# A change to a kernel

A Trainium2 kernel in raw Bass. Each change is traced through the code before it is run; then its result is given, and at the end why.

## The inputs

The reference program's inputs, by name, type and shape:

~~~text
L0_attn_x: float32 [2, 1024, 256]
L0_attn_Wq: float32 [256, 2048]
L0_attn_Wk: float32 [256, 512]
L0_attn_Wv: float32 [256, 512]
L0_attn_Wo: float32 [2048, 256]
L0_attn_head_scale: float32 [1, 16, 1, 1]
L0_ffn_gamma: float32 [256]
L0_ffn_beta: float32 [256]
L0_ffn_mu: float32 [256, 16, 128]
L0_ffn_scale: float32 [1]
L0_ffn_W1: float32 [16, 256, 64]
L0_ffn_b1: float32 [16, 64]
L0_ffn_W2: float32 [16, 64, 256]
L0_ffn_b2: float32 [16, 256]
~~~

## The kernel

This version passes the check below. Parts that the changes do not touch are left out, as marked.

~~~python
from collections import Counter
from contextlib import ExitStack
import concourse.bass as bass
import numpy as np
from concourse import mybir
F32 = mybir.dt.float32
F32R = mybir.dt.float32r
BF16 = mybir.dt.bfloat16
ALU = mybir.AluOpType
ACT = mybir.ActivationFunctionType
AX_X = mybir.AxisListType.X
P = 128
BANK = 512
# ... lines 14 to 16 left out
PARTS = ((0, 0), (0, 1), (1, 0))
def plan_attention(sequences, heads, groups):
    plan, deferred, later = [], [], []
# ... lines 20 to 22 left out
    def settle():
        plan.extend(deferred)
        deferred[:] = later
        later.clear()
    def weights(who, n):
        plan.append((f"load_q{n % 2}" if who == "q" else f"load_{who}", n))
        if who == "k":
            plan.append(("scale_k", n))
        plan.extend([("weights_hi", who, n), ("weights_lo", who, n)])
    def out_weights(H):
        plan.extend([(kind, H) for kind in ("load_o", "scale_out", "out_hi", "out_lo")])
    def rope(who, n):
        plan.append(("project", who, n))
        deferred.extend([(kind, who, n) for kind in ("take", "swap", "times_cos", "times_sin", "rope_add")])
    def split_rope(who, n):
        plan.extend([("rope_hi", who, n), ("rope_lo", who, n)])
    def top(H, i):
        plan.extend([("scores", H, i), ("max", H, i)])
        deferred.append(("exp", H, i))
    def weigh(H, w, p):
        plan.append(("weigh", H, w, p))
        if p == w:
            deferred.extend([("invert", H, w), ("mixed_hi", H, w), ("mixed_lo", H, w)])
    def output(H, w):
# ... lines 47 to 70 stand in the diff
            i = H - 4
            if n == 0:
                plan.extend([("mu_squares", i), ("mu_fold", i)])
            if n == 3:
                plan.extend([("mu_sums", i), ("mu_taken", i)])
        if H == 12 and n == 0:
            plan.append(("mu_norms",))
        if H == 12 and n == 3:
            plan.append(("mu_inv",))
# ... lines 80 to 102 left out
        if 7 <= r < 7 + pairs:
            j = r - 7
            if n == 0:
                plan.append(("row_unit", j))
            if n == 3:
                plan.extend([("turn_unit", j), ("unit_hi", j), ("unit_lo", j)])
    for step, (H, w, p) in enumerate(flow):
        n = step % len(tiles)
# ... lines 111 to 127 stand in the diff
            for i in {4: (0, 1), 5: (2,), 6: (3,), 7: (4,), 8: (5,)}.get(n, ()):
                top(H + 1, i)
        if n == 5 and group_ahead:
            if place == 1:
                rope("k", G + 1)
            if place == 2:
# ... lines 134 to 140 stand in the diff
            split_rope("k", G + 1)
        if H == 1 and n in (7, 9) and sequences > 1:
            turn_x(1, (n - 7) // 2)
        if step >= 2:
            weigh(*flow[step - 2])
        if n == 3 and H:
            output(H - 1, 3)
# ... lines 148 to 159 left out
def attend(shared, gamma_d, beta_d, row_scale_d, nc, y_sb, slot_vectors, mu_loaded, mu_d, x_d, wq_d, wk_d, wv_d, wo_d, head_scale_d, cos_d, sin_d, ident_d, hidden_d):
    B, N, D = x_d.shape
    DH = P
    HEADS = wq_d.shape[1] // DH
    GROUPS = wk_d.shape[1] // DH
    SHARE = HEADS // GROUPS
    TILES = N // P
    KT = D // P
    SCALE = DH ** -0.5
    PAIR = 2 * P
    assert TILES == 8 and KT == 2 and B == 2 and HEADS == 16
    E, S = mu_d.shape[1:]
    plan = plan_attention(B, HEADS, GROUPS)
    kinds, at = {}, {}
    for item in plan:
        at[item] = kinds.get(item[0], 0)
        kinds[item[0]] = at[item] + 1
    def count(kind, *which):
# ... lines 178 to 184 stand in the diff
    for item in plan:
        if item[0] == "scores" or item[0] in BANKS:
            n = banks_of(item)
            place = (place + n - 1) // n * n % 4
# ... lines 189 to 199 left out
    with ExitStack() as ctx:
        def sb(name, shape, dt=F32):
            return ctx.enter_context(nc.sbuf_tensor(name, shape, dt))
        def psum(name, shape, dt=F32):
            return ctx.enter_context(nc.psum_tensor(name, shape, dt))
        def sem(name):
            return ctx.enter_context(nc.semaphore(name))
        xT = (shared["xT"], sb("xT_1", [P, 2, KT, N], F32R))
        rows, units, ident, gamma, beta = (
            shared[name] for name in ("rows", "units", "ident", "gamma", "beta"))
        norms, inv_mu, ffn_scale = (shared[name] for name in ("norms", "inv_mu", "scale"))
# ... lines 211 to 219 stand in the diff
        rotated = sb("rotated", [P, N])
        cos_part = sb("cos_part", [P, 2, N])
        raw_k = sb("raw_k", [P, KT, DH])
        raw_v = sb("raw_v", [P, KT, DH])
        raw_q = sb("raw_q", [P, 2, KT, DH])
        raw_o = sb("raw_o", [P, D])
        wk_sb = sb("wk_sb", [P, 2, KT, DH], F32R)
# ... lines 227 to 235 stand in the diff
        row_sum = sb("row_sum", [P, 2, TILES])
        inv_sum = sb("inv_sum", [P, 2, TILES])
        bn = sb("bn", [P, 2, 6])
        mean_var = sb("mean_var", [P, TILES, 2])
# ... lines 240 to 246 left out
        row_factor = sb("row_factor", [P, TILES])
        ring = psum("ring", [P, 4 * BANK])
        turned = psum("turned", [P, 2, BANK])
# ... lines 250 to 257 stand in the diff
                engine.wait_ge(done[kind], count(kind, *which))
        def ring_cols(item, start, width):
            lo = ring_at[item] * BANK + start
            return ring[:, lo:lo + width]
        def sequence(who, n):
            return n // (HEADS if who == "q" else GROUPS)
        def columns(who, n):
            first = n % (HEADS if who == "q" else GROUPS) * DH
# ... lines 266 to 274 left out
        x_rows = x_d.rearrange("b (t p) d -> b p t d", p=P)
        wq_cols = wq_d.rearrange("(t c) n -> c t n", c=P)
        wk_cols = wk_d.rearrange("(t c) n -> c t n", c=P)
        wv_cols = wv_d.rearrange("(t c) n -> c t n", c=P)
        wo_rows = wo_d.rearrange("(h d) n -> d h n", d=DH)
# ... lines 280 to 289 stand in the diff
                    sp.dma_start(raw_k[:, :, :], wk_cols[:, :, columns("k", n)]).then_inc(done[kind], 16)
                if kind == "load_v":
                    (n,) = which
                    wait_stage(sp, "weights_lo", "v", n - 1)
                    sp.dma_start(raw_v[:, :, :], wv_cols[:, :, columns("v", n)]).then_inc(done[kind], 16)
                if kind in ("load_q0", "load_q1"):
                    (n,) = which
                    wait_stage(sp, "weights_lo", "q", n - 2)
                    sp.dma_start(raw_q[:, n % 2], wq_cols[:, :, columns("q", n)]).then_inc(done[kind], 16)
                if kind == "swap":
# ... lines 300 to 305 stand in the diff
                    (H,) = which
                    wait_stage(sp, "out_lo", H - 1)
                    sp.dma_start(raw_o[:, :], wo_rows[:, H % HEADS, :]).then_inc(done[kind], 16)
                if kind == "turn_exps" and tuple(which) == (2, 0, 0):
                    sp.dma_start(slot_vectors[:, :, :], mu_d.rearrange("(c p) e s -> p c (e s)", p=P)).then_inc(mu_loaded, 16)
                    sp.dma_start(gamma[:, :], gamma_d.rearrange("(a d) -> a d", a=1).broadcast_to([P, D])).then_inc(row_consts_loaded, 16)
                    sp.dma_start(beta[:, :], beta_d.rearrange("(a d) -> a d", a=1).broadcast_to([P, D])).then_inc(row_consts_loaded, 16)
# ... lines 313 to 327 stand in the diff
                        pe.wait_ge(done["add_output"], count("add_output", *which))
                    if kind == "mu_sums":
                        pe.wait_ge(done["mu_taken"], count("mu_taken", *which))
                    if kind == "turn_unit":
                        pe.wait_ge(done["unit_lo"], count("unit_lo", *which))
            for item in plan:
                kind, *which = item
                if kind == "mu_sums":
                    (i,) = which
                    pe.wait_ge(done["mu_fold"], i + 1)
                    pe.wait_ge(unit_ready, 2)
# ... lines 339 to 342 left out
                if kind == "turn_unit":
# ... lines 344 to 346 left out
                    for t in range(2):
                        for c in range(KT):
                            last = nc.tensor.transpose(ring_cols(item, (2 * c + t) * P, P), units[:, t, c * P:(c + 1) * P], ident[:, :])
                    last.then_inc(done[kind], 1)
                if kind == "turn_x":
                    b, c = which
                    pe.wait_ge(x_loaded[b], 16)
                    free_ring(item)
# ... lines 355 to 360 stand in the diff
                    b = sequence(who, n)
                    pe.wait_ge(done["weights_lo"], count("weights_lo", who, n))
                    pe.wait_ge(done["xT_lo"], count("xT_lo", b, KT - 1))
                    free_ring(item)
                    passes = [(c, a, m) for c in range(KT) for a, m in PARTS]
                    for half in range(N // BANK):
                        for k, (c, a, m) in enumerate(passes):
                            last = nc.tensor.matmul(ring_cols(item, half * BANK, BANK), w[:, a, c, :],
# ... lines 369 to 371 left out
                if kind == "turn_v":
                    (G,) = which
                    pe.wait_ge(done["take"], count("take", "v", G))
                    free_ring(item)
                    for t in range(TILES):
                        last = nc.tensor.transpose(ring_cols(item, t * P, P), taken[:, t * P:(t + 1) * P], ident[:, :])
                    last.then_inc(done[kind], 1)
# ... lines 379 to 405 stand in the diff
                    for k, (i, j) in enumerate(blocks):
                        last = nc.tensor.transpose(bank[:, k * P:(k + 1) * P], exps[w][:, i, j * P:(j + 1) * P], ident[:, :])
                    last.then_inc(done[kind], 1)
# ... lines 409 to 429 stand in the diff
                    window = window_at[H, w]
                    pe.wait_ge(done["mixed_lo"], window + 1)
                    pe.wait_ge(done["out_lo"], count("out_lo", H))
                    free_ring(item)
                    for t in range(2):
                        for k, (a, m) in enumerate(PARTS):
                            last = nc.tensor.matmul(ring_cols(item, t * D, D), mixed[:, window % 2, a, t * P:(t + 1) * P],
                                                    wo_sb[:, H % 2, m, :], start=k == 0, stop=k == 2)
# ... lines 438 to 447 stand in the diff
                    act.wait_ge(mu_loaded, 16)
                    if i:
                        act.wait_ge(done["mu_sums"], i)
# ... lines 451 to 460 left out
                if kind == "row_centre":
                    (j,) = which
                    act.wait_ge(done["row_inv_2"], 1)
                    for t in (2 * j, 2 * j + 1):
                        last = nc.scalar.activation(rows[:, t, :], row_of(t), ACT.Identity, bias=row_off_12[:, t:t + 1],
                                                    scale=row_inv_12[:, t:t + 1])
                    last.then_inc(done[kind], 1)
                if kind == "row_normal":
                    (j,) = which
                    act.wait_ge(done["row_centre"], j + 1)
                    for t in (2 * j, 2 * j + 1):
                        nc.scalar.activation(row_of(t), row_of(t), ACT.Identity, bias=row_off_1[:, t:t + 1],
                                             scale=row_inv_1[:, t:t + 1]).then_inc(normal_done, 1)
                if kind == "row_squares":
# ... lines 475 to 478 left out
                    for t in range(2):
                        last = nc.scalar.activation(units[:, t, :], rows[:, 2 * j + t, :], ACT.Square,
                                                    accum_out=row_sq[:, 2 * j + t:2 * j + t + 1])
# ... lines 482 to 485 left out
                if kind == "row_unit":
                    (j,) = which
                    act.wait_ge(done["row_scale"], 1)
                    if j:
                        act.wait_ge(done["turn_unit"], j)
# ... lines 491 to 493 left out
                if kind == "unit_hi":
                    (j,) = which
                    act.wait_ge(done["turn_unit"], j + 1)
                    act.wait_ge(done["project"], max(count(*item) for item in plan if item[0] == "project" and not sequence(*item[1:])))
# ... lines 498 to 500 left out
                if kind == "xT_hi":
                    b, c = which
                    act.wait_ge(done["turn_x"], count("turn_x", b, c))
                    nc.scalar.activation(xT[b][:, 0, c, :], ring_cols(("turn_x", b, c), 0, N), ACT.Copy).then_inc(done[kind], 1)
                if kind == "take":
                    who, n = which
                    act.wait_ge(done["project"], count("project", who, n))
                    earlier = takes.index((who, n)) - 1
                    if earlier >= 0:
                        if takes[earlier][0] == "v":
                            act.wait_ge(done["turn_v"], count("turn_v", takes[earlier][1]))
                        else:
# ... lines 513 to 523 stand in the diff
                    act.wait_ge(done["rope_add"], count("rope_add", who, n))
                    wait_stage(act, "scores", SHARE * (n - 1) - 1 if who == "k" else n - QUERIES, TILES - 1)
                    nc.scalar.activation(dst[:, 0, :], cos_part[:, ropes.index((who, n)) % 2, :], ACT.Copy).then_inc(done[kind], 1)
                if kind == "exp":
                    H, i = which
                    w = i // 2
                    act.wait_ge(done["max"], count("max", H, i))
# ... lines 531 to 545 stand in the diff
                    act.wait_ge(done["weigh"], count("weigh", H, w, w))
                    if window >= 2:
                        act.wait_ge(done["output"], window - 1)
# ... lines 549 to 557 stand in the diff
                steps[0] += 1
            def settle():
                dve.wait_ge(dve_step, steps[0])
            def variances():
                return mean_var[:, :, 1:2].rearrange("p t a -> p (t a)")
            for kind, *which in plan:
                if kind == "mu_taken":
                    (i,) = which
                    dve.wait_ge(done["mu_sums"], i + 1)
                    nc.vector.tensor_copy(norms[:, 2 * i:2 * i + 2], ring_cols(("mu_sums", i), 0, 2)).then_inc(done[kind], 1)
# ... lines 568 to 572 left out
                if kind == "row_stats":
                    (t,) = which
                    dve.wait_ge(done["add_output"], count("add_output", HEADS - 1, 3))
# ... lines 576 to 578 left out
                if kind == "row_vary":
                    settle()
                    nc.vector.tensor_scalar(row_std[:, :], variances(), LN_EPS, None, ALU.add).then_inc(done[kind], 1)
                if kind == "row_inv_1":
# ... lines 583 to 589 left out
                    nc.vector.tensor_scalar(row_std[:, :], row_inv_2[:, :], LN_EPS, None, ALU.add).then_inc(done[kind], 1)
                if kind == "row_inv_2":
# ... lines 592 to 598 left out
                    nc.vector.tensor_tensor(row_off_12[:, :], row_off_1[:, :], row_inv_2[:, :], ALU.mult).then_inc(done[kind], 1)
                if kind == "row_scale":
# ... lines 601 to 606 left out
                    nc.vector.tensor_scalar(row_factor[:, :], row_factor[:, :], ffn_scale[:, 0:1], None, ALU.mult).then_inc(done[kind], 1)
                if kind == "unit_lo":
                    (j,) = which
                    dve.wait_ge(done["unit_hi"], j + 1)
                    cols = slice(2 * j * P, 2 * (j + 1) * P)
                    nc.vector.tensor_tensor(xT[0][:, 1, :, cols], ring_cols(("turn_unit", j), 0, BANK).rearrange("p (c n) -> p c n", c=KT),
                                            xT[0][:, 0, :, cols].bitcast(F32), ALU.subtract).then_inc(done[kind], 1)
                if kind == "xT_lo":
                    b, c = which
# ... lines 616 to 638 stand in the diff
                    wait_stage(dve, "add_output", H - 2, w)
                    nc.vector.reciprocal(inv_sum[:, H % 2, 2 * w:2 * w + 2], row_sum[:, H % 2, 2 * w:2 * w + 2]).then_inc(done[kind], 1)
                if kind == "mixed_lo":
                    H, w = which
                    window = window_at[H, w]
                    dve.wait_ge(done["mixed_hi"], window + 1)
                    nc.vector.tensor_tensor(mixed[:, window % 2, 1, :], mix[:, window % 2, 0:PAIR],
                                            mixed[:, window % 2, 0, :].bitcast(F32), ALU.subtract).then_inc(done[kind], 1)
                if kind == "add_output":
                    H, w = which
                    dve.wait_ge(done["output"], count("output", H, w))
# ... lines 650 to 654 left out
                        last = nc.vector.scalar_tensor_tensor(y_row, ring_cols(("output", H, w), t * D, D), inv_sum[:, H % 2, i:i + 1],
                                                              y_row, ALU.mult, ALU.add)
                    last.then_inc(done[kind], 1)
        @block.gpsimd
        def _(pool):
            nc.gpsimd.memset(unit[:, 0:1], 1.0).then_inc(unit_ready, 1)
            nc.gpsimd.memset(unit[:, 1:2], SCALE).then_inc(unit_ready, 1)
            pool.wait_ge(unit_ready, 2)
            one, score_scale = unit[:, 0:1], unit[:, 1:2]
            for kind, *which in plan:
                if kind == "mu_fold":
                    (i,) = which
                    pool.wait_ge(done["mu_squares"], i + 1)
                    nc.gpsimd.tensor_tensor(units[:, 0, :], units[:, 0, :], units[:, 1, :], ALU.add).then_inc(done[kind], 1)
# ... lines 669 to 676 left out
                if kind == "scale_k":
                    (n,) = which
                    pool.wait_ge(done["load_k"], 16 * count("load_k", n))
                    nc.gpsimd.tensor_tensor(raw_k[:, :, :], raw_k[:, :, :], column(score_scale, raw_k), ALU.mult).then_inc(done[kind], 1)
                if kind in ("weights_hi", "weights_lo"):
                    who, n = which
                    source = {"q": raw_q[:, n % 2], "k": raw_k[:, :, :], "v": raw_v[:, :, :]}[who]
                    w = {"q": wq_sb[:, n % 2], "k": wk_sb, "v": wv_sb}[who]
                if kind == "weights_hi":
                    if who == "k":
                        pool.wait_ge(done["scale_k"], count("scale_k", n))
                    elif who == "v":
# ... lines 689 to 695 stand in the diff
                    nc.gpsimd.tensor_tensor(w[:, 1], source, w[:, 0].bitcast(F32), ALU.subtract).then_inc(done[kind], 1)
# ... lines 697 to 703 stand in the diff
                    (H,) = which
                    pool.wait_ge(done["scale_out"], count("scale_out", H))
                    wait_stage(pool, "output", H - 2, 3)
                    nc.gpsimd.tensor_tensor(wo_sb[:, H % 2, 0], raw_o[:, :], one.broadcast_to([P, D]), ALU.mult).then_inc(done[kind], 1)
                if kind == "out_lo":
                    (H,) = which
                    pool.wait_ge(done["out_hi"], count("out_hi", H))
                    nc.gpsimd.tensor_tensor(wo_sb[:, H % 2, 1], raw_o[:, :], wo_sb[:, H % 2, 0].bitcast(F32), ALU.subtract
                                            ).then_inc(done[kind], 1)
                if kind in ("times_cos", "times_sin", "rope_add", "rope_lo"):
                    who, n = which
                    order = ropes.index((who, n))
# ... lines 716 to 724 stand in the diff
                    nc.gpsimd.tensor_tensor(rotated[:, :], rotated[:, :], sin_sb[:, :], ALU.mult).then_inc(done[kind], 1)
                if kind == "rope_add":
                    pool.wait_ge(done["times_cos"], count("times_cos", who, n))
                    pool.wait_ge(done["times_sin"], count("times_sin", who, n))
                    nc.gpsimd.tensor_tensor(part, part, rotated[:, :], ALU.add).then_inc(done[kind], 1)
                if kind == "rope_lo":
                    dst = kT[:, n % 2] if who == "k" else qT[:, n % QUERIES]
                    pool.wait_ge(done["rope_hi"], count("rope_hi", who, n))
                    nc.gpsimd.tensor_tensor(dst[:, 1, :], part, dst[:, 0, :].bitcast(F32), ALU.subtract).then_inc(done[kind], 1)
def plan_experts(sequences, experts, tiles):
    plan = []
# ... lines 736 to 743 left out
    def output(v, pair):
# ... lines 745 to 751 left out
    def weigh(v, k):
# ... lines 753 to 837 left out
def soft_experts(nc, y_sb, raw_mu, mu_loaded, gamma_d, beta_d, mu_d, scale_d, w1_d, b1_d, w2_d, b2_d, ident_d, out_d):
    B, N, D = out_d.shape
    _, E, S = mu_d.shape
# ... lines 841 to 848 left out
def experts(nc, shared, y_sb, raw_mu, mu_loaded, mu_d, w1_d, b1_d, w2_d, b2_d, out_d):
    B, N, D = out_d.shape
    _, E, S = mu_d.shape
    H = w1_d.shape[2]
    TILES = N // P
    KT = D // P
    ES = E * S
    UNIT = 4
# ... lines 857 to 860 left out
    plan = plan_experts(B, E, TILES)
    kinds, at = {}, {}
    for item in plan:
        at[item] = kinds.get(item[0], 0)
        kinds[item[0]] = at[item] + 1
    def count(kind, *which):
        return at[(kind, *which)] + 1
# ... lines 868 to 873 left out
    with ExitStack() as ctx:
        def sb(name, shape, dt=F32):
            return ctx.enter_context(nc.sbuf_tensor(f"ffn_{name}", shape, dt))
        def psum(name, shape, dt=F32):
            return ctx.enter_context(nc.psum_tensor(f"ffn_{name}", shape, dt))
        def sem(name):
            return ctx.enter_context(nc.semaphore(f"ffn_{name}"))
        mu = sb("mu", [P, 2, KT, ES], F32R)
        ident, gamma, beta, scale, inv_mu = (shared[name] for name in ("ident", "gamma", "beta", "scale", "inv_mu"))
# ... lines 883 to 886 left out
        weights = sb("weights", [P, 2, UNIT, N], F32R)
# ... lines 888 to 892 left out
        hidden = sb("hidden_h", [P, UNIT, S])
# ... lines 894 to 911 left out
        neg_max = sb("neg_max2", [P, 2])
# ... lines 913 to 918 left out
        turned = psum("turned2", [P, 2, BANK])
        small = psum("small", [P, 2, BANK])
        spread_ps = psum("spread", [P, 2, BANK])
        done = {kind: sem(f"{kind}_done") for kind in kinds}
        consts_loaded, w1_loaded, w2_loaded, bias_ones_ready, slot_ones_ready = (
            sem("consts2_loaded"), sem("w1_loaded"), sem("w2_loaded"), sem("bias_ones_ready"), sem("slot_ones_ready"))
        dve_step, stored, normal_done = sem("dve_step2"), sem("stored"), sem("later_normal_done")
# ... lines 926 to 943 left out
        def _(sp):
            sp.dma_start(b1_sb[:, :], b1_d.rearrange("e h -> h e"), allow_slow_non_contiguous=True).then_inc(consts_loaded, 16)
            def load_weights(v):
                e = v % PER * UNIT
                if v:
                    sp.wait_ge(done["hidden"], v)
                for c in range(KT):
                    sp.dma_start(w1_sb[:, c], w1_d[e:e + UNIT, c * P:(c + 1) * P, :].rearrange("e p h -> p e h")).then_inc(w1_loaded, 16)
# ... lines 952 to 968 left out
        def _(pe):
            passes = [(c, a, m) for c in range(KT) for a, m in PARTS]
# ... lines 971 to 982 left out
            def free_turned(item):
                n = turned_at[item]
                if n >= 2:
# ... lines 986 to 992 left out
                    if kind == "wide":
                        first, half = which
                        widened = "widened_b" if half else "widened_a"
                        pe.wait_ge(done[widened], first + 1)
            for item in plan:
# ... lines 998 to 1024 left out
                if kind == "turn":
                    g, half = which
# ... lines 1027 to 1070 left out
                if kind == "peaks":
                    v, half = which
# ... lines 1073 to 1078 left out
                if kind == "wide":
                    v, half = which
# ... lines 1081 to 1103 left out
        def _(act):
            for item in plan:
# ... lines 1106 to 1118 left out
                if kind == "centre":
                    b, j = which
                    act.wait_ge(done["offsets"], 1)
                    for t in (2 * j, 2 * j + 1):
                        nc.scalar.activation(rows[b][:, t, :], flat(y_row(b, t)), ACT.Identity, bias=offset_12[:, b, t:t + 1],
                                             scale=inv_12[:, b, t:t + 1]).then_inc(done[kind], 1)
                    for t in (2 * j, 2 * j + 1):
                        if t == 2 * j:
                            act.wait_ge(done[kind], 2 * count(kind, *which))
                        nc.scalar.activation(flat(y_row(b, t)), flat(y_row(b, t)), ACT.Identity, bias=offset_1[:, b, t:t + 1],
                                             scale=inv_1[:, b, t:t + 1]).then_inc(normal_done, 1)
                if kind == "later_unit":
# ... lines 1131 to 1134 left out
                    for t in range(2):
                        last = nc.scalar.activation(units_at(b, j)[:, t, :], rows_at(b, j)[:, t, :], ACT.Copy,
                                                    scale=row_scale[:, b, 2 * j + t:2 * j + t + 1])
                    last.then_inc(done[kind], 1)
                if kind == "squares":
# ... lines 1140 to 1143 left out
                    for t in range(2):
                        last = nc.scalar.activation(units_at(b, j)[:, t, :], rows_at(b, j)[:, t, :], ACT.Square,
                                                    accum_out=squared[:, b, 2 * j + t:2 * j + t + 1])
# ... lines 1147 to 1158 left out
                if kind == "exp":
# ... lines 1160 to 1165 left out
                    nc.scalar.activation(exps[:, :], ring[:, :], ACT.Exp, bias=neg_max[:, g % 2:g % 2 + 1],
                                         scale=inv_mu[:, g % E:g % E + 1], accum_out=total[:, g % 2:g % 2 + 1]).then_inc(done[kind], 1)
# ... lines 1168 to 1178 left out
                if kind == "gelu":
# ... lines 1180 to 1184 left out
                    for k in range(UNIT):
                        e = v % PER * UNIT + k
                        last = nc.scalar.activation(hidden[0:H, k, :], small_at_item(("hidden", v))[0:H, k * S:(k + 1) * S], ACT.Gelu,
                                                    bias=b1_sb[:, e:e + 1])
# ... lines 1189 to 1210 left out
        def _(dve):
            steps = [0]
            def step(instruction):
                instruction.then_inc(dve_step, 1)
                steps[0] += 1
            def settle():
                dve.wait_ge(dve_step, steps[0])
# ... lines 1218 to 1226 left out
            for item in plan:
# ... lines 1228 to 1269 left out
                if kind == "unit_lo":
                    b, j = which
                    dve.wait_ge(done["unit_hi"], count("unit_hi", b, j))
                    cols = slice(j * 2 * P, (j + 1) * 2 * P)
                    nc.vector.tensor_tensor(rowsT[:, 1, :, cols], turned_at_item(("turn_unit", b, j)).rearrange("p (c n) -> p c n", c=KT),
                                            rowsT[:, 0, :, cols].bitcast(F32), ALU.subtract).then_inc(done[kind], 1)
# ... lines 1276 to 1295 left out
                if kind == "turned":
                    g, half = which
# ... lines 1298 to 1329 left out
                    nc.vector.tensor_tensor(slots[:, 1, ks, 0:D], small_at_item(("output", v, pair)).rearrange("p (k d) -> p k d", k=2),
                                            slots[:, 0, ks, 0:D].bitcast(F32), ALU.subtract).then_inc(done[kind], 1)
                if kind == "peak":
                    v, half = which
# ... lines 1334 to 1394 left out
                if kind == "normal_3":
                    b, half = which
# ... lines 1397 to 1444 left out
def program(nc, x, wq, wk, wv, wo, head_scale, gamma, beta, mu, scale, w1, b1, w2, b2, cos, sin, ident, hidden, out):
    B, N, D = x.shape
    with (nc.sbuf_tensor("y_sb", [P, B * N // P, D], F32) as y_sb,
          nc.sbuf_tensor("exps_and_mu", [P, D // P, mu.shape[1] * mu.shape[2]], F32) as exps, nc.semaphore("mu_loaded") as mu_loaded):
        attention(nc, y_sb, exps, mu_loaded, mu, x, wq, wk, wv, wo, head_scale, cos, sin, ident, hidden)
        soft_experts(nc, y_sb, exps, mu_loaded, gamma, beta, mu, scale, w1, b1, w2, b2, ident, out)
def kernel(**inputs):
# ... lines 1452 to 1457 left out
    for name in _INS:
        a = _np.ascontiguousarray(inputs[name])
        arrays[f"in_{name}_dram"] = a
        args.append(nc.dram_tensor(f"in_{name}_dram", a.shape, _mybir.dt.from_np(a.dtype), kind="ExternalInput").ap())
    for name, a in constants(1024, 128).items():
        arrays[f"{name}_dram"] = a
        args.append(nc.dram_tensor(f"{name}_dram", a.shape, _mybir.dt.from_np(a.dtype), kind="ExternalInput").ap())
    for i, (shape, dtype) in enumerate(_OUTS):
        dt = _mybir.dt.from_np(_np.dtype(dtype))
        args.append(nc.dram_tensor(f"out_{i}_dram", shape, dt, kind="ExternalOutput").ap())
# ... lines 1468 to 1471 left out
~~~

## The check

Each version is built for the chip and then run in the instruction-level simulator with its race detector on. The run must end, and the outputs must be finite and agree with the reference within bounds. A version can fail by a data race, a semaphore race, a deadlock, NaN or inf, wrong values, a read of memory that it has not written, or a refusal by the build. The simulator fills memory that was never written with NaN and refuses most reads of bytes that still belong to an earlier tile.

## Change 1, to the kernel above

~~~diff
--- before.py
+++ after.py
@@ -47,24 +47,32 @@
         plan.extend([("output", H, w), ("add_output", H, w)])
     def turn_x(b, c):
         plan.extend([("turn_x", b, c), ("xT_hi", b, c), ("xT_lo", b, c)])
-    for who, n in (("v", 0), ("k", 0), ("q", 0), ("q", 1)):
-        weights(who, n)
+    weights("k", 0)
+    weights("q", 0)
+    plan.append(("load_tables",))
+    weights("v", 0)
+    weights("q", 1)
     turn_x(0, 0)
     turn_x(0, 1)
-    for who in ("k", "q"):
-        rope(who, 0)
-        settle()
-    plan.extend([("project", "v", 0), ("take", "v", 0), ("turn_v", 0), ("v_hi", 0), ("v_lo", 0)])
-    split_rope("k", 0)
-    split_rope("q", 0)
+    def pieces(half):
+        for who in ("k", "q"):
+            plan.extend([(kind, who, half) for kind in ("near", "far", "join", "part_hi")])
+        plan.extend([("part_lo", who, half) for who in ("k", "q")])
+    plan.extend([("first", "k", 0), ("first", "q", 0), ("project", "v", 0), ("first", "k", 1), ("first", "q", 1)])
+    pieces(0)
+    plan.append(("take", "v", 0))
+    for i in range(2):
+        plan.extend([("scores", 0, i), ("max", 0, i), ("exp", 0, i)])
+    pieces(1)
+    plan.append(("turn_v", 0))
     rope("q", 1)
+    plan.extend([("v_copy", 0)])
+    weights("q", 2)
+    out_weights(0)
     settle()
-    out_weights(0)
-    for i in range(6):
+    for i in range(2, 6):
         top(0, i)
         settle()
-    split_rope("q", 1)
-    weights("q", 2)
     def early(H, n):
         pairs, first = 4, heads
         if 4 <= H < 12:
@@ -111,17 +119,21 @@
         following, ahead = H + 1 < total, H + 2 < total
         G, place = H // share, H % share
         group_ahead = G + 1 < sequences * groups
-        if n == 0:
+        if n == (0 if H else 4):
             if H + 3 < total:
                 weights("q", H + 3)
             if group_ahead and place in (0, 1):
                 weights("kv"[place], G + 1)
         if n == 4 and following:
             out_weights(H + 1)
-        plan.extend([("turn_exps", H, w, p), ("exps_hi", H, w, p), ("exps_lo", H, w, p)])
+        if H == 0 and n == 2 and sequences > 1:
+            plan.append(("load_x", 1))
+        plan.extend([("turn_exps", H, w, p), ("copy_a" if step % 2 == 0 else "copy_b", H, w, p)])
         settle()
         if n in (0, 2):
             top(H, 6 + n // 2)
+        if H == 0 and n == 1:
+            split_rope("q", 1)
         if n == 1 and ahead:
             rope("q", H + 2)
         if following:
@@ -134,7 +146,7 @@
                 plan.append(("project", "v", G + 1))
                 deferred.append(("take", "v", G + 1))
         if n == 9 and group_ahead and place == 2:
-            plan.extend([("turn_v", G + 1), ("v_hi", G + 1), ("v_lo", G + 1)])
+            plan.extend([("turn_v", G + 1), ("v_copy", G + 1)])
         if n == 7 and ahead:
             split_rope("q", H + 2)
         if n == 1 and group_ahead and place == 2:
@@ -178,7 +190,7 @@
         return at[(kind, *which)] + 1
     HELD = 3
     QUERIES = 2
-    BANKS = {"turn_x": 2, "mu_sums": 1, "turn_unit": 1, "project": 2, "turn_v": 2, "output": 1}
+    BANKS = {"turn_x": 2, "mu_sums": 1, "turn_unit": 1, "first": 1, "project": 2, "turn_v": 2, "output": 1}
     def banks_of(item):
         return (2 if item[2] >= 4 else 1) if item[0] == "scores" else BANKS[item[0]]
     ring_at, ring_before, held, place = {}, {}, {}, 0
@@ -211,9 +223,9 @@
         qT = sb("qT", [P, QUERIES, 2, N], F32R)
         kT = sb("kT", [P, 2, 2, N], F32R)
         taken = sb("taken", [P, N])
-        v_sb = sb("v_sb", [P, 2, 2, N], F32R)
+        v_sb = sb("v_sb", [P, 2, N])
         exps = [sb(f"exps{w}", [P, 2, (w + 1) * PAIR]) for w in range(4)]
-        exp_parts = sb("exp_parts", [P, HELD, 2, BANK], F32R)
+        exps_turned = sb("exps_turned", [P, HELD, BANK])
         mixed = sb("mixed", [P, 2, 2, PAIR], F32R)
         cos_sb = sb("cos_sb", [P, N])
         sin_sb = sb("sin_sb", [P, N])
@@ -227,9 +239,7 @@
         wv_sb = sb("wv_sb", [P, 2, KT, DH], F32R)
         wq_sb = sb("wq_sb", [P, 2, 2, KT, DH], F32R)
         wo_sb = sb("wo_sb", [P, 2, 2, D], F32R)
-        ident_b = sb("ident_b", [P, P], BF16)
-        hidden = sb("hidden", [P, P])
-        hidden_b = sb("hidden_b", [P, P], BF16)
+        hidden = sb("hidden", [P, N])
         head_scale = sb("head_scale", [P, HEADS])
         unit = sb("unit", [P, 2])
         neg_max = sb("neg_max", [P, 2, TILES])
@@ -250,8 +260,8 @@
         mix = psum("mix", [P, 2, BANK])
         done = {kind: sem(f"{kind}_done") for kind in kinds}
         row_consts_loaded, dve_step, normal_done = sem("row_consts_loaded"), sem("dve_step"), sem("normalised")
-        consts_loaded, tables_loaded, consts_ready, unit_ready = (
-            sem("consts_loaded"), sem("tables_loaded"), sem("consts_ready"), sem("unit_ready"))
+        ident_loaded, hidden_loaded, consts_ready, unit_ready, head_scale_loaded = (
+            sem("ident_loaded"), sem("hidden_loaded"), sem("consts_ready"), sem("unit_ready"), sem("head_scale_loaded"))
         x_loaded = [sem(f"x{b}_loaded") for b in range(B)]
         def wait_stage(engine, kind, *which):
             if (kind, *which) in at:
@@ -280,10 +290,15 @@
         block = ctx.enter_context(nc.Block())
         @block.sync
         def _(sp):
+            sp.dma_start(ident[:, :], ident_d).then_inc(ident_loaded, 16)
             sp.dma_start(y_sb[:, 0:TILES, :], x_rows[0]).then_inc(x_loaded[0], 16)
-            sp.dma_start(ident[:, :], ident_d).then_inc(consts_loaded, 16)
-            sp.dma_start(hidden[:, :], hidden_d).then_inc(consts_loaded, 16)
             for kind, *which in plan:
+                if kind == "load_tables":
+                    sp.dma_start(cos_sb[:, :], cos_d).then_inc(done[kind], 16)
+                    sp.dma_start(sin_sb[:, :], sin_d).then_inc(done[kind], 16)
+                if kind == "load_x":
+                    (b,) = which
+                    sp.dma_start(y_sb[:, b * TILES:(b + 1) * TILES, :], x_rows[b]).then_inc(x_loaded[b], 16)
                 if kind == "load_k":
                     (n,) = which
                     wait_stage(sp, "weights_lo", "k", n - 1)
@@ -300,6 +315,8 @@
                     sp.wait_ge(done["take"], count("take", *which))
                     if count(kind, *which) > 1:
                         sp.wait_ge(done["rope_add"], count(kind, *which) - 1)
+                    else:
+                        sp.wait_ge(done["join"], 4)
                     sp.dma_start(rotated[0:64, :], taken[64:128, :]).then_inc(done[kind], 16)
                     sp.dma_start(rotated[64:128, :], taken[0:64, :]).then_inc(done[kind], 16)
                 if kind == "load_o":
@@ -313,15 +330,17 @@
                     sp.dma_start(ffn_scale[:, :], row_scale_d.rearrange("(a d) -> a d", a=1).broadcast_to([P, 1])).then_inc(row_consts_loaded, 16)
         @block.tensor
         def _(pe):
-            pe.wait_ge(consts_ready, 2)
+            pe.wait_ge(ident_loaded, 16)
             def free_ring(item):
                 for kind, *which in ring_before[item]:
                     if kind == "turn_x":
                         pe.wait_ge(done["xT_lo"], count("xT_lo", *which))
+                    if kind == "first":
+                        pe.wait_ge(done["far"], count("far", *which))
                     if kind == "project":
                         pe.wait_ge(done["take"], count("take", *which))
                     if kind == "turn_v":
-                        pe.wait_ge(done["v_lo"], count("v_lo", *which))
+                        pe.wait_ge(done["v_copy"], count("v_copy", *which))
                     if kind == "scores":
                         pe.wait_ge(done["exp"], count("exp", *which))
                     if kind == "output":
@@ -355,6 +374,17 @@
                     for t in range(TILES):
                         last = nc.tensor.transpose(ring_cols(item, t * P, P), y_sb[:, b * TILES + t, c * P:(c + 1) * P], ident[:, :])
                     last.then_inc(done[kind], 1)
+                if kind == "first":
+                    who, half = which
+                    w = wk_sb if who == "k" else wq_sb[:, 0]
+                    pe.wait_ge(done["weights_lo"], count("weights_lo", who, 0))
+                    pe.wait_ge(done["xT_lo"], count("xT_lo", 0, KT - 1))
+                    free_ring(item)
+                    passes = [(c, a, m) for c in range(KT) for a, m in PARTS]
+                    for k, (c, a, m) in enumerate(passes):
+                        last = nc.tensor.matmul(ring_cols(item, 0, BANK), w[:, a, c, :], xT[0][:, m, c, half * BANK:(half + 1) * BANK],
+                                                start=k == 0, stop=k == len(passes) - 1)
+                    last.then_inc(done[kind], 1)
                 if kind == "project":
                     who, n = which
                     w = {"q": wq_sb[:, n % 2], "k": wk_sb, "v": wv_sb}[who]
@@ -379,27 +409,27 @@
                 if kind == "scores":
                     H, i = which
                     G = H // SHARE
-                    if i == 0:
+                    if H == 0:
+                        if i == 0:
+                                                    pe.wait_ge(done["part_lo"], count("part_lo", "q", i // 4))
+                    elif i == 0:
                         pe.wait_ge(done["rope_lo"], count("rope_lo", "q", H))
-                        pe.wait_ge(done["rope_lo"], count("rope_lo", "k", G))
+                        if G:
+                            pe.wait_ge(done["rope_lo"], count("rope_lo", "k", G))
                     free_ring(item)
                     width = (i + 1) * P
                     for lo in range(0, width, BANK):
                         hi = min(width, lo + BANK)
-                        diagonal = hi == width
                         for k, (a, m) in enumerate(PARTS):
                             last = nc.tensor.matmul(ring_cols(item, lo, hi - lo), qT[:, H % QUERIES, a, i * P:(i + 1) * P],
-                                                    kT[:, G % 2, m, lo:hi], start=k == 0, stop=k == 2 and not diagonal)
-                        if diagonal:
-                            last = nc.tensor.matmul(ring_cols(item, width - P, P), ident_b[:, :], hidden_b[:, :],
-                                                    start=False, stop=True)
+                                                    kT[:, G % 2, m, lo:hi], start=k == 0, stop=k == 2)
                     last.then_inc(done[kind], 1)
                 if kind == "turn_exps":
                     H, w, p = which
                     n = flow_at[tuple(which)]
                     pe.wait_ge(done["exp"], count("exp", H, 2 * w + 1))
                     if n >= 2:
-                        pe.wait_ge(done["exps_lo"], n - 1)
+                        pe.wait_ge(done["copy_b" if n % 2 else "copy_a"], n // 2)
                     bank = turned[:, n % 2, :]
                     j = 2 * p
                     blocks = [(0, j), (1, j), (1, j + 1)] if p == w else [(0, j), (1, j), (0, j + 1), (1, j + 1)]
@@ -409,21 +439,19 @@
                 if kind == "weigh":
                     H, w, p = which
                     n, G, window = flow_at[tuple(which)], H // SHARE, window_at[H, w]
-                    pe.wait_ge(done["exps_lo"], n + 1)
+                    pe.wait_ge(done["copy_b" if n % 2 else "copy_a"], n // 2 + 1)
                     if p == 0:
                         if window >= 2:
                             pe.wait_ge(done["mixed_lo"], window - 1)
                         if w == 0:
-                            pe.wait_ge(done["v_lo"], count("v_lo", G))
-                    parts = exp_parts[:, n % HELD]
+                            pe.wait_ge(done["v_copy"], count("v_copy", G))
                     for half in range(2):
                         j = 2 * p + half
                         alone = p == w and half == 1
                         out = mix[:, window % 2, P:PAIR] if alone else mix[:, window % 2, 0:PAIR]
                         cols = slice(PAIR, 3 * P) if alone else slice(half * PAIR, (half + 1) * PAIR)
-                        for k, (a, m) in enumerate(PARTS):
-                            last = nc.tensor.matmul(out, v_sb[:, G % 2, a, j * P:(j + 1) * P], parts[:, m, cols],
-                                                    start=j == 0 and k == 0, stop=alone and k == 2)
+                        last = nc.tensor.matmul(out, v_sb[:, G % 2, j * P:(j + 1) * P], exps_turned[:, n % HELD, cols],
+                                                start=j == 0, stop=alone)
                     last.then_inc(done[kind], 1)
                 if kind == "output":
                     H, w = which
@@ -438,10 +466,9 @@
                     last.then_inc(done[kind], 1)
         @block.scalar
         def _(act):
-            act.dma_start(cos_sb[:, :], cos_d).then_inc(tables_loaded, 16)
-            act.dma_start(sin_sb[:, :], sin_d).then_inc(tables_loaded, 16)
-            act.dma_start(head_scale[:, :], head_scale_d.rearrange("a h b c -> (a b c) h").broadcast_to([P, HEADS])).then_inc(tables_loaded, 16)
-            act.dma_start(y_sb[:, TILES:2 * TILES, :], x_rows[1]).then_inc(x_loaded[1], 16)
+            act.dma_start(hidden[:, N - P:N], hidden_d).then_inc(hidden_loaded, 16)
+            act.dma_start(head_scale[:, :], head_scale_d.rearrange("a h b c -> (a b c) h").broadcast_to([P, HEADS])
+                          ).then_inc(head_scale_loaded, 16)
             for kind, *which in plan:
                 if kind == "mu_squares":
                     (i,) = which
@@ -513,11 +540,17 @@
                             act.wait_ge(done["times_cos"], count("times_cos", *takes[earlier]))
                             act.wait_ge(done["swap"], 32 * count("swap", *takes[earlier]))
                     nc.scalar.activation(taken[:, :], ring_cols(("project", who, n), 0, N), ACT.Copy).then_inc(done[kind], 1)
-                if kind == "v_hi":
+                if kind == "v_copy":
                     (G,) = which
                     act.wait_ge(done["turn_v"], count("turn_v", G))
                     wait_stage(act, "weigh", SHARE * (G - 1) - 1, 3, 3)
-                    nc.scalar.activation(v_sb[:, G % 2, 0, :], ring_cols(("turn_v", G), 0, N), ACT.Copy).then_inc(done[kind], 1)
+                    nc.scalar.activation(v_sb[:, G % 2, :], ring_cols(("turn_v", G), 0, N), ACT.Copy).then_inc(done[kind], 1)
+                if kind == "part_hi":
+                    who, half = which
+                    dst = kT if who == "k" else qT
+                    cols = slice(half * BANK, (half + 1) * BANK)
+                    act.wait_ge(done["join"], count("join", *which))
+                    nc.scalar.activation(dst[:, 0, 0, cols], cos_part[:, "kq".index(who), cols], ACT.Copy).then_inc(done[kind], 1)
                 if kind == "rope_hi":
                     who, n = which
                     dst = kT[:, n % 2] if who == "k" else qT[:, n % QUERIES]
@@ -531,15 +564,15 @@
                     wait_stage(act, "turn_exps", H - 1, w, w)
                     wait_stage(act, "invert", H - 2, w)
                     nc.scalar.activation(exps[w][:, i % 2, 0:(i + 1) * P], ring_cols(("scores", H, i), 0, (i + 1) * P), ACT.Exp,
-                                         bias=neg_max[:, H % 2, i:i + 1], accum_out=row_sum[:, H % 2, i:i + 1]
+                                         bias=neg_max[:, H % 2, i:i + 1], scale=-1.0, accum_out=row_sum[:, H % 2, i:i + 1]
                                          ).then_inc(done[kind], 1)
-                if kind == "exps_hi":
+                if kind == "copy_a":
                     H, w, p = which
                     n, width = flow_at[tuple(which)], width_of(w, p)
                     act.wait_ge(done["turn_exps"], n + 1)
                     if n >= HELD:
                         act.wait_ge(done["weigh"], n - HELD + 1)
-                    nc.scalar.activation(exp_parts[:, n % HELD, 0, 0:width], turned[:, n % 2, 0:width], ACT.Copy).then_inc(done[kind], 1)
+                    nc.scalar.activation(exps_turned[:, n % HELD, 0:width], turned[:, n % 2, 0:width], ACT.Copy).then_inc(done[kind], 1)
                 if kind == "mixed_hi":
                     H, w = which
                     window = window_at[H, w]
@@ -549,9 +582,9 @@
                     nc.scalar.activation(mixed[:, window % 2, 0, :], mix[:, window % 2, 0:PAIR], ACT.Copy).then_inc(done[kind], 1)
         @block.vector
         def _(dve):
-            dve.wait_ge(consts_loaded, 2 * 16)
-            nc.vector.tensor_copy(ident_b[:, :], ident[:, :]).then_inc(consts_ready, 1)
-            nc.vector.tensor_copy(hidden_b[:, :], hidden[:, :]).then_inc(consts_ready, 1)
+            dve.wait_ge(hidden_loaded, 16)
+            nc.vector.memset(hidden[:, 0:N - P], 0.0).then_inc(consts_ready, 1)
+            dve.wait_ge(consts_ready, 1)
             steps = [0]
             def step(instruction):
                 instruction.then_inc(dve_step, 1)
@@ -616,23 +649,43 @@
                     dve.wait_ge(done["xT_hi"], count("xT_hi", b, c))
                     nc.vector.tensor_tensor(xT[b][:, 1, c, :], ring_cols(("turn_x", b, c), 0, N),
                                             xT[b][:, 0, c, :].bitcast(F32), ALU.subtract).then_inc(done[kind], 1)
-                if kind == "v_lo":
-                    (G,) = which
-                    dve.wait_ge(done["v_hi"], count("v_hi", G))
-                    nc.vector.tensor_tensor(v_sb[:, G % 2, 1, :], ring_cols(("turn_v", G), 0, N),
-                                            v_sb[:, G % 2, 0, :].bitcast(F32), ALU.subtract).then_inc(done[kind], 1)
+                if kind in ("near", "far", "join", "part_lo"):
+                    who, half = which
+                    cols = slice(half * BANK, (half + 1) * BANK)
+                    part = cos_part[:, "kq".index(who), cols]
+                if kind == "near":
+                    dve.wait_ge(done["first"], count("first", *which))
+                    dve.wait_ge(done["load_tables"], 2 * 16)
+                    nc.vector.tensor_tensor(part, ring_cols(("first", who, half), 0, BANK), cos_sb[:, cols], ALU.mult).then_inc(done[kind], 1)
+                if kind == "far":
+                    if count(kind, *which) > 1:
+                        dve.wait_ge(done["join"], count(kind, *which) - 1)
+                    far = ring_cols(("first", who, half), 0, BANK)
+                    nc.vector.tensor_tensor(rotated[0:64, cols], far[64:128], sin_sb[64:128, cols], ALU.mult)
+                    nc.vector.tensor_tensor(rotated[64:128, cols], far[0:64], sin_sb[0:64, cols], ALU.mult).then_inc(done[kind], 1)
+                if kind == "join":
+                    dve.wait_ge(done["near"], count("near", *which))
+                    dve.wait_ge(done["far"], count("far", *which))
+                    nc.vector.tensor_tensor(part, part, rotated[:, cols], ALU.subtract).then_inc(done[kind], 1)
+                if kind == "part_lo":
+                    dst = kT if who == "k" else qT
+                    dve.wait_ge(done["part_hi"], count("part_hi", *which))
+                    nc.vector.tensor_tensor(dst[:, 0, 1, cols], part, dst[:, 0, 0, cols].bitcast(F32), ALU.subtract).then_inc(done[kind], 1)
                 if kind == "max":
                     H, i = which
                     dve.wait_ge(done["scores"], count("scores", H, i))
                     wait_stage(dve, "exp", H - 2, i)
-                    nc.vector.tensor_reduce(neg_max[:, H % 2, i:i + 1], ring_cols(("scores", H, i), 0, (i + 1) * P),
-                                            AX_X, ALU.max, negate=True).then_inc(done[kind], 1)
-                if kind == "exps_lo":
+                    width = (i + 1) * P
+                    tile = ring_cols(("scores", H, i), 0, width)
+                    nc.vector.tensor_tensor_reduce(tile, tile, hidden[:, N - width:N], -1.0, 3.0e38, ALU.add, ALU.min,
+                                                   neg_max[:, H % 2, i:i + 1]).then_inc(done[kind], 1)
+                if kind == "copy_b":
                     H, w, p = which
                     n, width = flow_at[tuple(which)], width_of(w, p)
-                    dve.wait_ge(done["exps_hi"], n + 1)
-                    nc.vector.tensor_tensor(exp_parts[:, n % HELD, 1, 0:width], turned[:, n % 2, 0:width],
-                                            exp_parts[:, n % HELD, 0, 0:width].bitcast(F32), ALU.subtract).then_inc(done[kind], 1)
+                    dve.wait_ge(done["turn_exps"], n + 1)
+                    if n >= HELD:
+                        dve.wait_ge(done["weigh"], n - HELD + 1)
+                    nc.vector.tensor_copy(exps_turned[:, n % HELD, 0:width], turned[:, n % 2, 0:width]).then_inc(done[kind], 1)
                 if kind == "invert":
                     H, w = which
                     dve.wait_ge(done["exp"], count("exp", H, 2 * w + 1))
@@ -689,7 +742,10 @@
                         pool.wait_ge(done["load_v"], 16 * count("load_v", n))
                     else:
                         pool.wait_ge(done[f"load_q{n % 2}"], 16 * count(f"load_q{n % 2}", n))
-                    wait_stage(pool, "project", who, n - 2 if who == "q" else n - 1)
+                    if (who, n) in (("k", 1), ("q", 2)):
+                        pool.wait_ge(done["first"], 4)
+                    else:
+                        wait_stage(pool, "project", who, n - 2 if who == "q" else n - 1)
                     nc.gpsimd.tensor_tensor(w[:, 0], source, column(one, source), ALU.mult).then_inc(done[kind], 1)
                 if kind == "weights_lo":
                     pool.wait_ge(done["weights_hi"], count("weights_hi", who, n))
@@ -697,7 +753,7 @@
                 if kind == "scale_out":
                     (H,) = which
                     pool.wait_ge(done["load_o"], 16 * count("load_o", H))
-                    pool.wait_ge(tables_loaded, 3 * 16)
+                    pool.wait_ge(head_scale_loaded, 16)
                     nc.gpsimd.tensor_tensor(raw_o[:, :], raw_o[:, :], head_scale[:, H % HEADS:H % HEADS + 1].broadcast_to([P, D]),
                                             ALU.mult).then_inc(done[kind], 1)
                 if kind == "out_hi":
@@ -716,9 +772,11 @@
                     part = cos_part[:, order % 2, :]
                 if kind == "times_cos":
                     pool.wait_ge(done["take"], count("take", who, n))
-                    pool.wait_ge(tables_loaded, 3 * 16)
+                    pool.wait_ge(done["load_tables"], 2 * 16)
                     if order >= 2:
                         pool.wait_ge(done["rope_lo"], count("rope_lo", *ropes[order - 2]))
+                    else:
+                        pool.wait_ge(done["part_lo"], 4)
                     nc.gpsimd.tensor_tensor(part, taken[:, :], cos_sb[:, :], ALU.mult).then_inc(done[kind], 1)
                 if kind == "times_sin":
                     pool.wait_ge(done["swap"], 32 * count("swap", who, n))
~~~

### Trace

1. Hunks in order.
- Planner start: weights order becomes k0, q0, `load_tables`, v0, q1. Head 0's rope becomes `first`/`near`/`far`/`join`/`part_hi`/`part_lo`, by 512-column half; scores (0,0) and (0,1) come before the second half's `near` to `part_lo`.
- Flow: weights of later heads for H=0 move to n=4; `load_x` is added; `exps_hi/lo` become alternating `copy_a` (ACT) and `copy_b` (DVE); `split_rope("q", 1)` moves to n=1.
- `turn_v` is followed by `v_copy`. `BANKS` gains `first`: 1.
- Buffers: `v_sb` and `exps_turned` become single F32, `hidden` becomes [P, N], and the bf16 copies go.
- Semaphores: `ident_loaded`, `hidden_loaded` and `head_scale_loaded` replace the shared ones.
- SP: load order, `load_tables`, `load_x`, a wait before the first `swap`.
- PE: new `free_ring` cases, `first`, changed `scores` waits, the mask matmul removed, fp32 `weigh`.
- ACT: `v_copy`, `part_hi`, `exp` with `scale=-1.0`, `copy_a`.
- DVE: memset of `hidden`, the rope pieces, `tensor_tensor_reduce`, `copy_b`.
- Pool: waits for `weights_hi`, `scale_out`, `times_cos`.

2. Constants. SP loads `ident` on its own semaphore and PE waits `ident_loaded` 16. ACT loads `hidden[:, N - P:N]`, 128 columns; DVE waits 16, writes columns 0:896, and waits `consts_ready` 1. All 1024 columns have a writer before the first `max`. The two table DMAs share `done["load_tables"]`, and both readers wait for 32, the full sum, so partial completions cannot satisfy it. The `head_scale` reader waits 16. These close.

3. Does the sign of the mask and maximum hold? With scalar -1.0, add and min, the tile becomes -(s+h) and `neg_max` its minimum, that is -max(s+h). `exp` with scale -1.0 and this bias gives exp(s+h-max). For width 256, `hidden[:, 768:1024]` has zeros and then the triangular block, matching the diagonal tile. The exact operand order of the builder's instruction is not printed; this reading is consistent. One PSUM tensor input and one SBUF input respects the Vector engine's limit on PSUM inputs, and the write is fp32.

4. Rope arithmetic. `far` writes `rotated[0:64]` from PSUM partitions 64:128 times `sin_sb[64:128]`. The old route multiplied swapped rows by `sin_sb[0:64]` and added. `join` subtracts, which agrees if the sin table changes sign between halves; the table is not printed. Only the second `far` instruction increments, on the same Vector queue as the first, and `join` waits for it. `far` number 2 waits `join` 1 before overwriting `rotated`. No fault is shown.

5. PE ring, by hand, with place rounded to the item's size. turn_x(0,0) takes banks 0-1, turn_x(0,1) 2-3, first k0 bank 0, first q0 bank 1, project v0 2-3, first k1 bank 0, first q1 bank 1, scores(0,0) bank 2, scores(0,1) bank 3. turn_v(0) takes 0-1, project q1 2-3, scores(0,2) bank 0, scores(0,3) bank 1, scores(0,4) (two banks) 2-3, scores(0,5) 0-1. The lines filling `ring_before` are left out; by its use it names the earlier holders of these banks.

6. Waits for scores of head 0. `part_lo` is appended in the order k0, q0, k1, q1, so its counts are 1, 2, 3, 4. The code is `if H == 0: if i == 0: pe.wait_ge(done["part_lo"], count("part_lo", "q", i // 4))`. At i=0 this waits for 2: the first halves of k and q. For i = 1 to 7 there is no such wait. Scores (0,0) to (0,3) read columns below 512 only, so 2 is enough.

7. Scores (0,4): width 640. It reads `qT[:, 0, a, 512:640]` for a = 0 and 1, and `kT[:, 0, m, 0:512]` then `kT[:, 0, m, 512:640]`. With `PARTS` it reads the low part of k in pass (0,1) and the low part of q in pass (1,0). Columns 512:640 of the low parts are written by DVE in `part_lo` k1 and q1, counts 3 and 4.

8. Does another wait supply that order? Its `free_ring` concerns project q1, so PE waits `take` q1 on ACT. ACT's order is part_hi k1, part_hi q1, v_copy, take q1; take q1 waits for project q1 and, through the earlier take, for turn_v. That puts it after `part_hi`, hence `join` q1, but `part_lo` q1 only follows `part_hi` on DVE and nothing on ACT's side waits for it. Earlier PE waits: turn_v needs `far` q1, which precedes `part_lo`; project q1 needs exp(0,0) and exp(0,1), whose maxima come before the second pieces on DVE; scores (0,2) and (0,3) need v_copy. Pool's `times_cos` does wait `part_lo` 4, but scores (0,4) does not wait for `times_cos`. So no chain from `part_lo` k1 or q1 reaches scores (0,4).

9. Scores (0,5), by contrast, waits exp(0,2) and exp(0,3), whose maxima follow `part_lo` on the DVE queue. The hole is therefore the single tile i=4. The architecture page of the Trainium skill says engines run in parallel and order one another only through semaphores, so plan order between DVE and PE means nothing here.

10. Copies and weigh. For n=2, turn_exps waits `copy_a` 1; for n=3, `copy_b` 1. Weigh n=2 waits `copy_a` 2. Reuse of slot n%3 at n=3 waits weigh 1. Each count names the right copy.

11. Reuse of weights and rope buffers. q2 overwrites `wq_sb` slot 0 after `first` reaches 4, all four `first` stages; k1 does likewise. q1's `times_cos` waits `part_lo` 4 before overwriting `cos_part`, and the first `swap` waits `join` 4 before `rotated`. `rope_hi` of q2 into `qT` slot 0 waits scores (0,7). These hold. `v_sb` falls by 8 KiB and `exp_parts` by 6 KiB per partition, while `hidden` grows by 3.5 KiB, so space shrinks.

12. Weighing. No deadlock and no refusal appears in the printed lines. The one fault met is scores (0,4) on PE reading the second-half low parts of `kT` and `qT` while DVE's `part_lo` k1 and q1 may still be writing, or not yet have written, them. It is unordered on every schedule, so the race detector should name it. Stale or NaN bytes could appear only if timing lets PE arrive early, which is less certain. The forecast is a data race.

Verdict before the run: it fails with a data race (chance of passing: 4 in 100).

### Result

The version failed with a data race.

~~~text
RaceCondition: Single-core race (core 0)
READ(qT) without proper synchronization with prior op WRITE(qT) which is DVE instruction #27, but this READ is only synchronized with DVE instructions through #25.
Prior Instruction I-9243 : DVE TensorTensor wait:S[part_hi_done]>=4 out=[dt.float32r@qT_set+1536:[[4096, 128], [1, 512]]] in=[dt.float32@cos_part_set+1536:[[2048, 128], [1, 512]], dt.float32@qT_set+512:[[4096, 128], [1, 512]]] op=AluOpType.subtract  update:S[part_lo_done]++1
Current Instruction I-487 :  PE Matmult out=[dt.float32@ring_set+1024:[[2048, 128], [1, 512]]] in=[dt.float32r@kT_set:[[4096, 128], [1, 512]], dt.float32r@qT_set+1536:[[4096, 128], [1, 128]]] start_tensor_calc=False stop_tensor_calc=True tile_size=(128, 128) tile_position=(0, 0) 
~~~

## Trying a fix

Steps 7 and 8 found this fault. I-487 is the matmul of scores (0,4) that reads `qT` from +1536, the low part's column 512; I-9243 is `part_lo` of q1, fourth increment of `part_lo_done`. PE's wait in step 6 covers only 2; a wait at i == 4 must supply 4.

~~~diff
--- before.py
+++ after.py
@@ -411,6 +411,6 @@
                     G = H // SHARE
                     if H == 0:
-                        if i == 0:
-                                                    pe.wait_ge(done["part_lo"], count("part_lo", "q", i // 4))
+                        if i in (0, 4):
+                            pe.wait_ge(done["part_lo"], count("part_lo", "q", i // 4))
                     elif i == 0:
                         pe.wait_ge(done["rope_lo"], count("rope_lo", "q", H))
~~~

At i = 4, `i // 4` is 1, so PE waits for `part_lo` 4, after all low parts and, through `part_hi`, all high parts. Both `part_lo` pieces stand on DVE before the maxima of scores (0,2), and need only `first` and ACT's copies, so no cycle arises. Tiles 5 to 7 follow on PE's queue. The remaining risk is a second fault that this race hid, in the `far` pieces, the reduce or the left-out lines. Chance of passing: 88 in 100.

The patched version passed the check.

The run confirms that the patch cures the reported race under the check; the patched version was not run on a chip. It gives up only the overlap of scores (0,4) with the unfinished second half, which was the fault. The forecast's "need only `first` and ACT's copies" is false: `near` also waits `load_tables` for 32. No hunk was tested alone.

## Why change 1 failed

The rule that decides the case is in the Trainium skill's architecture page: engines run in parallel and only semaphores order them. Before the change, `rope_lo` of q and of k each covered all the columns of head 0, so one wait at i = 0 protected every tile behind it on PE. Split into halves, that place covers only the first. A chip is exposed too: PE could use stale low parts. Not run there.

The trace in hindsight. Steps 6 to 8 decided it, and step 9 also holds. Likely the #25 of the message is `join` q1, where the chain of step 8 ends.

Steps 3, 4 and 5 leaned on unprinted things: the operand order of `tensor_tensor_reduce`, the sign of the sin table, and the filling of `ring_before`. The patched version keeps all three and passes, which settles the first two for this check. The message's bank confirms the placement of scores (0,4).

To carry over. When a producer is split into halves with their own counts, work out for each consumer trip which half its columns reach and check that a wait for that count, or a chain of waits that implies it, stands on that trip or on an earlier one of the same queue, since a wait for the first half's count alone does not cover the second half.
